# A change to a kernel

A Trainium2 kernel in raw Bass. Each change is traced through the code before it is run; then its result is given, and at the end why.

## The inputs

The reference program's inputs, by name, type and shape:

~~~text
L0_attn_x: float32 [4, 512, 128]
L0_attn_norm_w: float32 [128]
L0_attn_Wq: float32 [128, 128]
L0_attn_Wk: float32 [128, 128]
L0_attn_Wv: float32 [128, 128]
L0_attn_Wbeta: float32 [8, 128]
L0_attn_bbeta: float32 [8]
L0_attn_Wig: float32 [8, 128]
L0_attn_big: float32 [8]
L0_attn_Wog: float32 [8, 128]
L0_attn_bog: float32 [8]
L0_attn_Wout: float32 [128, 128]
L0_attn_bout: float32 [128]
L0_ffn_weight: float32 [128, 128]
L0_ffn_aux_weight1: float32 [128, 128]
L0_ffn_aux_weight2: float32 [128, 128]
L0_ffn_bias: float32 [128]
L1_attn_weight: float32 [2048, 128]
L1_ffn_router_w: float32 [128, 8]
L1_ffn_router_b: float32 [8]
L1_ffn_w1: float32 [8, 128, 512]
L1_ffn_b1: float32 [8, 512]
L1_ffn_w2: float32 [8, 512, 128]
L1_ffn_b2: float32 [8, 128]
L1_ffn_game_emb: float32 [8, 128]
L2_attn_w_qkv: float32 [128, 384]
L2_attn_wo: float32 [128, 128]
L2_attn_lambda_q1: float32 [8]
L2_attn_lambda_q2: float32 [8]
L2_attn_lambda_k1: float32 [8]
L2_attn_lambda_k2: float32 [8]
L2_attn_norm_w: float32 [16, 8]
L2_ffn_router_w: float32 [8, 128]
L2_ffn_w1: float32 [8, 128, 512]
L2_ffn_w2: float32 [8, 512, 128]
L3_attn_Wq: float32 [128, 128]
L3_attn_Wk: float32 [128, 128]
L3_attn_Wv: float32 [128, 128]
L3_attn_norm_w: float32 [8, 16]
L3_attn_Wo: float32 [128, 128]
L3_attn_bo: float32 [128]
L3_attn_diff_weight: float32 []
L3_ffn_gate_w: float32 [128, 8]
L3_ffn_w1: float32 [8, 128, 64]
L3_ffn_w2: float32 [8, 64, 128]
L3_ffn_w3: float32 [8, 128, 64]
~~~

## The kernel

This version passes the check below. Parts that the changes do not touch are left out, as marked.

~~~python
from contextlib import ExitStack
import numpy as np
import concourse.bass as bass
from concourse import mybir
F32 = mybir.dt.float32
BF16 = mybir.dt.bfloat16
ALU = mybir.AluOpType
ACT = mybir.ActivationFunctionType
AX = mybir.AxisListType.X
P = 128
B, L, C = 4, 512, 128
NT = B * L // P
TB = L // P
# ... lines 14 to 18 left out
NH0, DH0 = 8, 16
# ... lines 20 to 22 left out
class Signal:
    def __init__(self, nc, ctx, name):
        self.sem = ctx.enter_context(nc.semaphore(name))
        self.start = 0
    def at(self, n):
        return n + self.start
    def credit(self, eng):
        eng.sem_inc(self.sem, 1)
# ... lines 31 to 33 left out
class Chain:
    def __init__(self, eng, signal, base=0):
        self.eng, self.counted, self.base, self.n = eng, signal, base, 0
    def link(self, ins):
        self.n += 1
        ins.then_inc(self.counted.sem, 1)
        self.eng.wait_ge(self.counted.sem, self.counted.at(self.base + self.n))
# ... lines 41 to 63 left out
def constants():
# ... lines 65 to 75 left out
    sin = np.tile(np.concatenate([-np.sin(ang), np.sin(ang)], axis=1), (1, 2 * NH0)).astype(np.float32)
# ... lines 77 to 99 left out
class Kernel:
    def __init__(self, nc, ctx, a, out):
        self.nc, self.ctx, self.a, self.out = nc, ctx, a, out
        self.named = {}
        sb = self.sb
        self.X = sb("X", [P, NT, C])
        self.N = sb("N", [P, NT, C])
        self.nT = sb("nT", [P, NT * P])
        self.ident = sb("ident", [P, P])
        self.identb = sb("identb", [P, P], BF16)
        self.stats = sb("stats", [P, NT, 6])
        self.mv = sb("mv", [P, NT, 2])
        self.rs = sb("rs", [P, 4, NT])
        self.psum = ctx.enter_context(nc.psum_tensor("psum", [P, 8, 512], F32))
        self.banks = [self.psum[:, i, :] for i in range(8)]
        self.cw = sb("cw", [P, NT, E])
        self.rt = sb("rt", [P, 8, NT, E])
        self.prefer = sb("prefer", [P, E])
        self.loads = 0
    def sb(self, name, shape, dt=F32, ctx=None):
        return (ctx or self.ctx).enter_context(self.nc.sbuf_tensor(name, shape, dt))
# ... lines 121 to 124 left out
    def load(self):
# ... lines 126 to 128 left out
        with nc.Block() as block:
            @block.sync
            def _(sp):
                sp.dma_start(self.X[:], a["x"]).then_inc(loaded.sem, 16)
                sp.dma_start(self.ident[:], a["ident"]).then_inc(loaded.sem, 16)
                sp.dma_start(self.prefer[:], a["prefer"]).then_inc(loaded.sem, 16)
            @block.vector
            def _(dve):
                dve.wait_ge(loaded.sem, 48)
                dve.tensor_copy(self.identb[:], self.ident[:]).then_inc(made.sem, 1)
        loaded.passed(48)
        made.passed(1)
    def store(self):
        stored = self.semaphore_of("stored")
        with self.nc.Block() as block:
            @block.sync
            def _(sp):
                sp.dma_start(self.out, self.X[:]).then_inc(stored.sem, 16)
                sp.wait_ge(stored.sem, 16)
    def normalise(self, rms=False, sync=None):
        nc, X, N, nT, rs, mv = self.nc, self.X, self.N, self.nT, self.rs, self.mv
        step = self.semaphore_of("norm_step")
# ... lines 151 to 154 left out
        with nc.Block() as block:
# ... lines 156 to 158 left out
            def _(dve):
                ch = Chain(dve, step)
                for t in range(NT):
                    last = dve.bn_stats(self.stats[:, t, :], X[:, t, :])
# ... lines 163 to 166 left out
                dve.tensor_scalar(rs[:, 0, :], mv[:, :, 1], LN_EPS, None, ALU.add).then_inc(variance.sem, 1)
                dve.wait_ge(root.sem, root.at(1))
                ch.link(dve.reciprocal(rs[:, 2, :], rs[:, 1, :]))
                if rms:
                    ch.link(dve.tensor_tensor(rs[:, 3, :], mv[:, :, 1], rs[:, 2, :], ALU.mult))
                    ch.link(dve.tensor_tensor(rs[:, 3, :], rs[:, 3, :], rs[:, 2, :], ALU.mult))
                    dve.tensor_scalar(rs[:, 0, :], rs[:, 3, :], 1e-6, None, ALU.add).then_inc(variance.sem, 1)
# ... lines 174 to 176 left out
                for t in range(NT):
                    ins = dve.tensor_scalar(N[:, t, :], X[:, t, :], mv[:, t, 0:1], rs[:, 2, t:t + 1],
# ... lines 179 to 182 left out
            def _(act):
# ... lines 184 to 186 left out
                for b in range(B):
                    act.wait_ge(turned.sem, turned.at(b + 1))
                    act.activation(nT[:, b * L:(b + 1) * L], self.banks[b][:], ACT.Copy)
            @block.tensor
            def _(pe):
                for b in range(B):
                    pe.wait_ge(rows.sem, rows.at(b + 1))
                    for j in range(TB):
                        last = pe.transpose(self.banks[b][:, j * P:(j + 1) * P], N[:, b * TB + j, :], self.ident[:])
# ... lines 196 to 201 left out
    def ffn0(self):
        nc, a = self.nc, self.a
        wload = self.semaphore_of("ffn0_weights")
        first = wload.start == 0
# ... lines 206 to 220 left out
        w, banks, X, y = self.f0w, self.banks, self.X, self.f0y
        with nc.Block() as block:
            @block.tensor
            def _(pe):
# ... lines 225 to 230 left out
                for b in range(B):
                    for j in range(TB):
                        t = b * TB + j
                        last = pe.matmul(banks[b][:, j * P:(j + 1) * P], self.nT[:, t * P:(t + 1) * P],
# ... lines 235 to 237 left out
            def _(dve):
# ... lines 239 to 243 left out
                for b in range(B):
                    dve.wait_ge(lin.sem, lin.at(b + 1))
                    dve.tensor_tensor(y[:, b * TB:(b + 1) * TB, :], banks[b][:].rearrange("p (t c) -> p t c", t=TB),
                                      self.f0bias[:].unsqueeze(1).broadcast_to([P, TB, P]),
                                      ALU.add).then_inc(biased.sem, 1)
                for b in range(B):
                    dve.wait_ge(tanhed.sem, tanhed.at(b + 1))
                    s = slice(b * TB, (b + 1) * TB)
                    dve.scalar_tensor_tensor(out=X[:, s, :], in0=y[:, s, :], scalar=0.5, in1=X[:, s, :],
                                             op0=ALU.mult, op1=ALU.add)
            @block.scalar
            def _(act):
                for b in range(B):
                    act.wait_ge(biased.sem, biased.at(b + 1))
                    s = slice(b * TB, (b + 1) * TB)
# ... lines 259 to 263 left out
    def gla(self):
        nc, a, X, nT, banks, psum = self.nc, self.a, self.X, self.nT, self.banks, self.psum
        stage = ExitStack()
        def sb(name, shape, dt=F32):
            return self.sb(f"g_{name}", shape, dt, stage)
        W3 = 3 * C
        NG = 3 * NH0
        WA = sb("WA", [P, W3 + NG])
        NWC = sb("NWC", [P, 1])
        GB = sb("GB", [P, NG])
        WO = sb("WO", [P, C])
        BO = sb("BO", [P, C])
        COS = sb("COS", [P, TB * 2 * C])
        SIN = sb("SIN", [P, TB * 2 * C])
        UPTO = sb("UPTO", [P, P])
        AFTER = sb("AFTER", [P, P])
        FUT = sb("FUT", [P, L])
        FUTB = sb("FUTB", [P, L], BF16)
        HM = sb("HM", [P, NH0])
        BM = sb("BM", [P, P])
        ONES = sb("ONES", [P, P])
        MINUS = sb("MINUS", [P, P])
        Z = sb("Z", [P, 4, NT, NG])
        LS = sb("LS", [P, NT, NG])
        SG = sb("SG", [P, NT, 2 * NH0])
        EF = sb("EF", [P, NT, NH0])
        EE = sb("EE", [P, NT, NH0])
        EM = sb("EM", [P, NT, NH0])
        GV = sb("GV", [P, NT, NH0])
        GE = sb("GE", [P, NT, NH0])
        MD = sb("MD", [P, NT])
        HS = sb("HS", [P, 2, P])
# ... lines 296 to 307 stand in the diff
        YO = sb("YO", [P, 2, C])
        YT = sb("YT", [P, 2, C])
        UM = sb("UM", [P, C])
        M = sb("M", [P, B, C])
        loaded = self.semaphore_of("gla_load")
        arrays = [(WA, "gla_w"), (NWC, "gla_nw"), (GB, "gla_gb"), (WO, "gla_wo"), (BO, "gla_bo"), (COS, "cos"),
                  (SIN, "sin"), (UPTO, "upto"), (AFTER, "after"), (FUT, "future"), (HM, "headmask"),
                  (BM, "blockmask")]
        def load(sp):
            for dst, name in arrays:
                sp.dma_start(dst[:], a[name]).then_inc(loaded.sem, 16)
            sp.wait_ge(loaded.sem, 16 * len(arrays))
        self.normalise(rms=True, sync=load)
        names = "weighted gates logs exps sums sumexp step".split()
        loop_names = ("tile cumul expand proj expo decay rot vv qkT qkTc "
                 "sim attn mixed yo state yT yTc outp x rope ystep").split()
        S = {n: self.semaphore_of(f"gla_{n}") for n in names + loop_names}
        with nc.Block() as block:
            @block.gpsimd
            def _(pool):
                for n in loop_names:
                    S[n].credit(pool)
            @block.tensor
            def _(pe):
                pe.wait_ge(S["weighted"].sem, 1)
                for t in range(NT):
                    last = pe.matmul(banks[0][:, t * NG:(t + 1) * NG], nT[:, t * P:(t + 1) * P], WA[:, W3:W3 + NG],
# ... lines 335 to 337 left out
                for n, m in enumerate((UPTO, AFTER, ONES)):
                    last = pe.matmul(banks[1 + n][:, 0:NT * NH0], m[:], LS[:, :, 0:NH0], start=True, stop=True)
                last.then_inc(S["sums"].sem, 1)
            @block.scalar
            def _(act):
                act.wait_ge(S["logs"].sem, 1)
                act.activation(Z[:, 3], Z[:, 1], ACT.Exp, scale=-1.0).then_inc(S["exps"].sem, 1)
# ... lines 345 to 347 left out
                act.activation(SG[:], LS[:, :, NH0:NG], ACT.Exp)
                act.wait_ge(S["sums"].sem, 1)
                for n, e in enumerate((EF, EE, EM)):
                    last = act.activation(e[:], banks[1 + n][:, 0:NT * NH0].rearrange("p (t h) -> p t h", h=NH0),
                                          ACT.Exp)
                last.then_inc(S["sumexp"].sem, 1)
            @block.vector
            def _(dve):
                ch = Chain(dve, S["step"])
                dve.memset(ONES[:], 1.0)
                dve.memset(MINUS[:], -1.0)
                dve.memset(M[:], 0.0)
                dve.tensor_copy(FUTB[:], FUT[:])
                dve.tensor_scalar(WA[:], WA[:], NWC[:, 0:1], None, ALU.mult).then_inc(S["weighted"].sem, 1)
                dve.tensor_tensor(X[:], X[:], BO[:].unsqueeze(1).broadcast_to([P, NT, C]), ALU.add)
                dve.wait_ge(S["gates"].sem, 1)
                z, az, neg = Z[:, 0], Z[:, 1], Z[:, 2]
                ch.link(dve.tensor_tensor(z, banks[0][:, 0:NT * NG].rearrange("p (t g) -> p t g", g=NG),
                                          GB[:].unsqueeze(1).broadcast_to([P, NT, NG]), ALU.add))
                ch.link(dve.tensor_scalar(neg, z, -1.0, None, ALU.mult))
                dve.tensor_tensor(az, z, neg, ALU.max).then_inc(S["logs"].sem, 1)
                ch.link(dve.tensor_scalar(neg, neg, 0.0, None, ALU.max))
                dve.wait_ge(S["exps"].sem, 2)
                dve.scalar_tensor_tensor(out=LS[:], in0=neg, scalar=-1.0, in1=Z[:, 3], op0=ALU.mult,
                                         op1=ALU.subtract).then_inc(S["logs"].sem, 1)
                dve.wait_ge(S["sumexp"].sem, 1)
                ch.link(dve.tensor_scalar(GV[:], SG[:, :, 0:NH0], DH0 ** -0.5, None, ALU.mult))
                dve.tensor_tensor(GE[:], GV[:], EE[:], ALU.mult)
# ... lines 376 to 524 stand in the diff
        scored = self.semaphore_of("route_scored")
        step = self.semaphore_of("route_step")
        shifted = self.semaphore_of("route_shifted")
        powered = self.semaphore_of("route_powered")
        steps_seen = []
        s3 = [P, NT, E]
        def over(col):
            return col.unsqueeze(2).broadcast_to(s3)
        with nc.Block() as block:
            @block.gpsimd
            def _(pool):
                for s in counted:
                    if not s.start:
                        s.credit(pool)
            @block.tensor
            def _(pe):
                for t in range(NT):
                    last = pe.matmul(self.banks[0][:, t * E:(t + 1) * E], nT[:, t * P:(t + 1) * P], weights,
                                     start=True, stop=True)
                last.then_inc(scored.sem, 1)
            @block.scalar
            def _(act):
                if kind != 1:
                    act.wait_ge(shifted.sem, shifted.at(1))
                    act.activation(rt[:, 1], rt[:, 0], ACT.Exp).then_inc(powered.sem, 1)
            @block.vector
            def _(dve):
                ch = Chain(dve, step)
                logits = self.banks[0][:, 0:NT * E].rearrange("p (t e) -> p t e", e=E)
                v, e, best, tie, first = rt[:, 0], rt[:, 1], rt[:, 2], rt[:, 3], rt[:, 4]
                def best_of(values, into):
# ... lines 556 to 558 left out
                    ch.link(dve.tensor_tensor(tie, tie, self.prefer[:].unsqueeze(1).broadcast_to(s3), ALU.mult))
# ... lines 560 to 562 left out
                if kind == 1:
                    ch.link(dve.tensor_tensor(v, logits, bias.unsqueeze(1).broadcast_to(s3), ALU.add))
                    best_of(v, first)
                    dve.tensor_scalar(cw[:], first, 0.5, None, ALU.mult)
                else:
# ... lines 568 to 570 left out
                    ch.link(dve.tensor_reduce(best[:, :, 1], e, AX, ALU.add))
# ... lines 572 to 574 left out
                    ch.link(dve.scalar_tensor_tensor(out=v, in0=first, scalar=-4.0, in1=e, op0=ALU.mult, op1=ALU.add))
                    best_of(v, rt[:, 5])
                    ch.link(dve.tensor_tensor(first, first, rt[:, 5], ALU.add))
                    if kind == 3:
                        dve.tensor_tensor(cw[:], first, e, ALU.mult)
                    else:
                        ch.link(dve.tensor_tensor(first, first, e, ALU.mult))
                        ch.link(dve.tensor_reduce(best[:, :, 3], first, AX, ALU.add))
                        ch.link(dve.tensor_scalar(best[:, :, 4], best[:, :, 3], 1e-9, 2.0, ALU.add, ALU.mult))
# ... lines 584 to 591 left out
    def moe(self, kind):
        nc, a, X, nT, cw, banks = self.nc, self.a, self.X, self.nT, self.cw, self.banks
        rload = self.semaphore_of("moe_small")
        if rload.start == 0:
            self.mw1 = self.sb("mw1", [P, 2, HI])
            self.mw2 = self.sb("mw2", [P, 2, IT, P])
            self.mh = self.sb("mh", [P, 2, IT, L])
# ... lines 599 to 615 left out
        S = {n: self.semaphore_of(f"moe_{n}") for n in names}
# ... lines 617 to 620 left out
        def each_expert(eng, body):
            with eng.Fori(0, E // 2) as i:
                for p in range(2):
                    body(i, p)
        with nc.Block() as block:
            @block.sync
            def _(sp):
                def expert(i, p, e):
                    sp.dma_start(self.mw1[:, p, :], w1[bass.ds(e, 1)].rearrange("e p n -> p (e n)")
                                 ).then_inc(S[f"weights{p}"].sem, 16)
                    sp.dma_start(self.mw2[:, p].rearrange("p a b -> p (a b)"),
                                 w2[bass.ds(e, 1)].rearrange("e p n -> p (e n)")).then_inc(S[f"weights{p}"].sem, 16)
                for p in range(2):
                    expert(0, p, p)
                with sp.Fori(1, E // 2) as i:
# ... lines 636 to 639 left out
            def _(pe):
                def up(i, p, u):
                    n = (i * 2 + p) * U + u
                    for it in range(IT):
                        if u:
                            pe.wait_ge(S["gelu"].sem, n * IT + S["gelu"].at(it + 1 - IT))
                        pe.matmul(banks[it], self.mw1[:, p, it * P:(it + 1) * P], nT[:, u * L:(u + 1) * L],
# ... lines 647 to 658 left out
                def expert(i, p):
                    pe.wait_ge(S[f"weights{p}"].sem, i * 32 + S[f"weights{p}"].at(32))
                    if one:
                        for it in range(IT):
                            last = pe.matmul(banks[6][:, it:it + 1], self.mw1[:, p, it * P:(it + 1) * P],
                                             self.game[:, bass.ds(i * 2 + p, 1)], start=True, stop=True)
# ... lines 665 to 692 left out
            def _(dve):
                with dve.Fori(0, E // 2) as i:
                    ch = Chain(dve, S["step"], i * 2 * U)
                    for p in range(2):
                        e = i * 2 + p
                        if one:
                            dve.wait_ge(S["gamed"].sem, e + S["gamed"].at(1))
                            dve.scalar_tensor_tensor(
                                out=self.b1e[:, p, :], in0=banks[6][:, 0:IT], scalar=0.1,
                                in1=self.b1[:, bass.ds(e, 1), :].rearrange("p e n -> p (e n)"),
                                op0=ALU.mult, op1=ALU.add).then_inc(S["bias"].sem, 1)
# ... lines 704 to 728 left out
    def ffn3(self):
        nc, a, X, nT, cw, banks = self.nc, self.a, self.X, self.nT, self.cw, self.banks
# ... lines 731 to 750 left out
        S = {n: self.semaphore_of(f"f3_{n}") for n in names}
        self.route(3, self.f3r[:], None, [S["proj"], S["z"], S["x"]])
        n_, z, th, h, hT = self.f3n, self.f3z, self.f3t, self.f3h, self.f3hT
        M = NT // 2
# ... lines 755 to 758 left out
        def drive(eng, step):
            for s in range(2):
                step(s, s)
            with eng.Fori(1, M - 1) as i:
                for p in range(2):
                    step(i * 2 + p, p)
            for s in range(2):
                step(NT - 2 + s, s, last=s + 1)
        with nc.Block() as block:
            @block.gpsimd
            def _(pool):
                def stage_tile(t, p, first):
                    if not first:
                        pool.wait_ge(S["proj"].sem, t + S["proj"].at(-1))
                    pool.tensor_copy(n_[:, p, :], nT[:, bass.ds(t * P, P)]).then_inc(S["tile"].sem, 1)
# ... lines 774 to 779 left out
            def _(pe):
                def project(t, p, first=False):
# ... lines 782 to 786 left out
                    last.then_inc(S["proj"].sem, 1)
# ... lines 788 to 795 left out
                def step(t, p, last=0):
                    if not last:
                        project(t + 2, p)
                    pe.wait_ge(S["h"].sem, t + S["h"].at(1))
                    for it in range(IT):
                        turn = pe.transpose(banks[4 + p][:, it * P:(it + 1) * P], h[:, p, it * P:(it + 1) * P],
                                            self.ident[:])
                    turn.then_inc(S["turned"].sem, 1)
                    if not (isinstance(t, int) and t == 0):
                        down(t - 1, 1 - p, isinstance(t, int) and t <= 2)
# ... lines 806 to 810 left out
            def _(act):
# ... lines 812 to 815 left out
                def step(t, p, last=0):
                    if last < 2:
                        tanh(t + 1, 1 - p)
                    act.wait_ge(S["turned"].sem, t + S["turned"].at(1))
                    act.activation(hT[:, p, :], banks[4 + p], ACT.Copy).then_inc(S["hT"].sem, 1)
# ... lines 821 to 823 left out
            def _(dve):
                def hidden(t, p, first=False):
                    dve.wait_ge(S["proj"].sem, t + S["proj"].at(1))
# ... lines 827 to 839 left out
                def residual(t, p):
                    dve.wait_ge(S["out"].sem, t + S["out"].at(1))
                    xt = X[:, bass.ds(t, 1), :].rearrange("p o c -> p (o c)")
                    dve.tensor_tensor(xt, banks[6 + p][:, 0:P], xt, ALU.add).then_inc(S["x"].sem, 1)
                def step(t, p, last=0):
                    static = isinstance(t, int)
                    if last < 2:
                        hidden(t + 1, 1 - p, static and t == 0)
                    if not (static and t == 0):
                        residual(t - 1, 1 - p)
# ... lines 850 to 854 left out
    def attention(self, kind):
        nc, a, X, N, nT, psum, banks = self.nc, self.a, self.X, self.N, self.nT, self.psum, self.banks
# ... lines 857 to 859 left out
        GROUPS = 8
# ... lines 861 to 865 left out
        def sb(name, shape, dt=F32):
            return self.sb(f"{name}_{kind}", shape, dt, stage)
# ... lines 868 to 884 left out
        else:
# ... lines 886 to 895 left out
            WO = sb("WO", [P, C])
# ... lines 897 to 911 left out
        S = {n: self.semaphore_of(f"at_{n}") for n in names}
# ... lines 913 to 918 left out
        if kind != 1:
            with nc.Block() as block:
# ... lines 921 to 929 left out
                def _(act):
# ... lines 931 to 933 left out
                    if kind == 2:
                        act.wait_ge(S["fixed"].sem, S["fixed"].at(1))
                        act.activation(LD[:], LD[:], ACT.Exp).then_inc(S["vready"].sem, 1)
                @block.vector
                def _(dve):
# ... lines 939 to 941 left out
                    if kind == 2:
                        ch.link(dve.tensor_tensor(LSC[:], LAM[:, 0:2], LAM[:, 2:4], ALU.mult))
                        dve.tensor_reduce(LD[:], LSC[:], AX, ALU.add).then_inc(S["fixed"].sem, 1)
# ... lines 945 to 956 left out
        class Item:
            def __init__(self, G, b, off, first, last):
                self.real = not (first and b + off < 0) and not (last and b + off >= B)
                self.G, self.b = G + (b + off) // B, (b + off) % B
                self.p = self.b % 2
                self.first = first and b + off == 0
                self.first4 = first and b + off < B
            def count(self, name, per, done):
                v = self.G * (B * per) + (self.b * per + done + S[name].start)
                return v
        def drive(eng, step, before=None):
            if before:
                before()
            for b in range(B):
                step(0, b, True, False)
            with eng.Fori(1, GROUPS - 1) as G:
                for b in range(B):
                    step(G, b, False, False)
            for b in range(B):
                step(GROUPS - 1, b, False, True)
# ... lines 977 to 990 left out
        with nc.Block() as block:
            @block.sync
            def _(sp):
                def weights(G, first):
                    for s in range(2):
                        if not first:
                            sp.wait_ge(S["proj"].sem, Item(G, 0, 0, first, False).count("proj", 2, s - 1))
# ... lines 998 to 1002 left out
            def _(pool):
# ... lines 1004 to 1023 left out
                def step(G, b, first, last):
                    new = Item(G, b, 3, first, last)
                    if kind != 1:
                        it = Item(G, b, 0, first, last)
                        it.first_b1 = first and b <= 1
                        values(it)
                    if new.real:
                        if peaks and not new.first4:
                            pool.wait_ge(S["shifted"].sem, new.count("shifted", 1, -3))
                        if not peaks and not new.first4:
                            pool.wait_ge(S["score"].sem, new.count("score", T, -3 * T))
                        parts(new)
                drive(pool, step, start)
            @block.tensor
            def _(pe):
                def project(it, s):
# ... lines 1040 to 1043 left out
                    pe.matmul(banks[0], wst[:, s, :], nT[:, it.b * L:(it.b + 1) * L],
                              start=True, stop=True).then_inc(S["proj"].sem, 1)
# ... lines 1046 to 1055 left out
                def bank_free(entry, now, mid):
# ... lines 1057 to 1059 left out
                    if user != PLACE:
                        pe.wait_ge(S["exp"].sem, now.count("exp", T, user + 1 - (T if before else 0)))
                    elif before:
                        pe.wait_ge(S["shifted"].sem, now.count("shifted", 1, 1))
# ... lines 1064 to 1138 left out
                def step(G, b, first, last):
                    old, now, mid, nxt, new = (Item(G, b, o, first, last) for o in (-1, 0, 1, 2, 3))
                    for i in range(T):
                        if new.real and i == AT_FIRST:
                            project(new, 0)
                        if new.real and i == AT_SECOND:
                            project(new, 1)
                        score(now, i, mid)
                        if peaks and nxt.real:
                            peak(nxt, i)
                        if peaks and mid.real and i == AT_PLACE:
                            place(mid, now)
                        if old.real:
                            if kind == 1:
                                value(old, i)
                                if i == T - 2:
                                    gather(old, 0)
                                if i == T - 1:
                                    gather(old, 1)
                            else:
                                if i in AT_VALUE:
                                    value(old, AT_VALUE.index(i))
                                if i == AT_GATHER[0]:
                                    gather(old)
                drive(pe, step, start)
                end = Item(GROUPS - 1, B - 1, 0, False, True)
# ... lines 1165 to 1169 left out
            def _(act):
                act.preload_act_table(ACT.Exp)
                def high(it, s):
                    act.wait_ge(S["proj"].sem, it.count("proj", 2, s + 1))
                    act.activation(HIGH[:, s, :], banks[0], ACT.Copy).then_inc(S["high"].sem, 1)
# ... lines 1175 to 1184 left out
                def take(it):
# ... lines 1186 to 1188 left out
                    act.activation(OT[:], banks[2], ACT.Copy).then_inc(S["taken"].sem, 1)
# ... lines 1190 to 1193 left out
                def step(G, b, first, last):
                    old, now, new = (Item(G, b, o, first, last) for o in (-1, 0, 3))
                    now.second = first and b == 1
                    for i in range(T):
                        exp(now, i)
                        if new.real and i in (AT_FIRST, AT_SECOND):
                            high(new, int(i == AT_SECOND))
                        if kind != 1 and old.real and i == AT_TAKE:
                            take(old)
# ... lines 1203 to 1206 left out
            def _(dve):
                st, st2 = S["step"], S["pstep"]
                def rest(it, s):
# ... lines 1210 to 1212 left out
                    dve.scalar_tensor_tensor(out=REST[:, s, :], in0=HIGH[:, s, :], scalar=masks[:, 2 - 2 * s:3 - 2 * s],
                                             in1=banks[0], op0=ALU.mult, op1=ALU.add).then_inc(S["rest"].sem, 1)
# ... lines 1215 to 1236 left out
                    dve.wait_ge(st.sem, it.count("step", 1, 1))
                    dve.scalar_tensor_tensor(out=mid, in0=MAXI[:, it.p], scalar=-1.0, in1=hi, op0=ALU.mult,
                                             op1=ALU.subtract).then_inc(S["negated"].sem, 1)
                def shift(it):
                    dve.wait_ge(S["placed"].sem, it.count("placed", 1, 1))
                    dve.tensor_tensor(QM[:, it.p, :], score_bank(PLACE), QS[:, it.b, :], ALU.add).then_inc(S["shifted"].sem, 1)
# ... lines 1243 to 1261 left out
                def join(it, part=range(4)):
# ... lines 1263 to 1275 left out
                    if 2 in part:
                        dve.wait_ge(st2.sem, it.count("pstep", 3, 2))
                        dve.tensor_tensor(TMP[:], O.rearrange("p t s w -> p (t s) w")[:, :, 0:DV],
                                          INV[:].rearrange("p t s -> p (t s)").unsqueeze(2)
                                          .broadcast_to([P, TB * slots, DV]), ALU.mult).then_inc(st2.sem, 1)
                    if 3 in part:
                        dve.wait_ge(st2.sem, it.count("pstep", 3, 3))
                        dve.tensor_tensor(out.rearrange("p t (h d) -> p t h d", h=heads_g), both[:, :, :, 0, :],
                                          both[:, :, :, 1, :], ALU.add).then_inc(S["joined"].sem, 1)
# ... lines 1285 to 1297 left out
                def step(G, b, first, last):
                    old, now, mid, nxt, new = (Item(G, b, o, first, last) for o in (-1, 0, 1, 2, 3))
                    for i in range(T):
                        if peaks and nxt.real:
                            reduce(nxt, i)
                        if peaks and mid.real and i == 0:
                            negate(mid)
                        if peaks and i >= T - slots and new.real:
                            mask(new, [i - (T - slots)])
                        if peaks and i >= T - 2 and old.real:
                            join(old, [0] if i == T - 2 else [1])
                        if peaks and mid.real and i == AT_PLACE + 1:
                            shift(mid)
                        if new.real and i in (AT_FIRST + 1, AT_SECOND + 1):
                            rest(new, int(i == AT_SECOND + 1))
                        if kind == 1 and old.real:
                            if i == TB:
                                take(old, 0)
                    if kind == 1:
                        if old.real:
                            take(old, 1)
                            join1(old, 0)
                            join1(old, 1)
                        invert(now)
                        if new.real:
                            mask(new)
                        return
                    if old.real:
                        join(old, [2, 3])
                drive(dve, step, start)
                end = Item(GROUPS - 1, B - 1, 0, False, True)
# ... lines 1329 to 1358 left out
    def attention_out(self, kind, S, ON, NW, WO, MIX, BO, EX):
        nc, X, banks = self.nc, self.X, self.banks
        step, sqrt_in, sqrt_out = S["step"], S["negated"], S["placed"]
        ready, proj, turned, taken = S["shifted"], S["gathered"], S["value"], S["taken"]
# ... lines 1363 to 1365 left out
        G = 16 if kind == 2 else 1
# ... lines 1367 to 1369 left out
        with nc.Block() as block:
            @block.vector
            def _(dve):
# ... lines 1373 to 1377 left out
                dve.tensor_scalar(RM[:, 1, :], RM[:, 0, :], 1.0 / W, eps, ALU.mult, ALU.add).then_inc(sqrt_in.sem, 1)
# ... lines 1379 to 1395 left out
                for b in range(B):
                    dve.wait_ge(proj.sem, proj.at(b + 1))
# ... lines 1398 to 1406 left out
            def _(act):
                act.wait_ge(sqrt_in.sem, sqrt_in.at(1))
                act.activation(RM[:, 2, :], RM[:, 1, :], ACT.Sqrt).then_inc(sqrt_out.sem, 1)
                if kind == 3:
                    for b in range(B):
                        act.wait_ge(turned.sem, turned.at(b + 1))
                        act.activation(ONT[:, b * L:(b + 1) * L], banks[b], ACT.Copy).then_inc(taken.sem, 1)
            @block.tensor
            def _(pe):
# ... lines 1416 to 1421 left out
                for b in range(B):
# ... lines 1423 to 1427 left out
                    last.then_inc(proj.sem, 1)
# ... lines 1429 to 1487 left out
~~~

## The check

Each version is built for the chip and then run in the instruction-level simulator with its race detector on. The run must end, and the outputs must be finite and agree with the reference within bounds. A version can fail by a data race, a semaphore race, a deadlock, NaN or inf, wrong values, a read of memory that it has not written, or a refusal by the build. The simulator fills memory that was never written with NaN and refuses most reads of bytes that still belong to an earlier tile.

## Change 1, to the kernel above

~~~diff
--- before.py
+++ after.py
@@ -296,12 +296,12 @@
         CU = sb("CU", [P, 2, NH0, P])
         T1 = sb("T1", [P, 2 * C])
         T2 = sb("T2", [P, 2 * C])
-        QK = sb("QK", [P, 2, 2 * C])
+        QK = sb("QK", [P, B, 2 * C])
         QKT = sb("QKT", [P, 2, 2 * C])
         QX = sb("QX", [P, 2, NH0, P])
-        VG = sb("VG", [P, 2, C])
-        VE = sb("VE", [P, 2, C])
-        D = sb("D", [P, 2, NH0 * P])
+        VG = sb("VG", [P, B, C])
+        VE = sb("VE", [P, B, C])
+        D = sb("D", [P, B, NH0 * P])
         A = sb("A", [P, 2, NH0 * P])
         Y1 = sb("Y1", [P, C])
         Y2 = sb("Y2", [P, C])
@@ -376,149 +376,204 @@
                 ch.link(dve.tensor_tensor(Z[:, 0, :, 0:NH0], EM[:], HM[:].unsqueeze(1).broadcast_to([P, NT, NH0]),
                                           ALU.mult))
                 dve.tensor_reduce(MD[:], Z[:, 0, :, 0:NH0], AX, ALU.add)
-        def tile(ap, c, b):
-            return ap[:, bass.ds(c + b * TB, 1)]
-        def per_head(ap, c, b, w):
-            return tile(ap, c, b).rearrange("p o h -> p (o h)").unsqueeze(2).broadcast_to([P, NH0, w])
+        class Item:
+            def __init__(self, c, b, off=0, first=False, last=False):
+                k, self.b = (b + off) // B, (b + off) % B
+                self.real = not (first and b + off < 0) and not (last and b + off >= B)
+                self.n = c * B + (b + off)
+                self.p = self.b % 2
+                self.tile = c + (k + self.b * TB)
+                self.column = c * P + (k * P + self.b * L)
+                self.angles = c * (2 * C) + k * 2 * C
+        def need(eng, name, it, done):
+            if not (isinstance(it.n, int) and it.n + done <= 0):
+                eng.wait_ge(S[name].sem, it.n + S[name].at(done))
+        def drive(eng, step):
+            for b in range(B):
+                step(0, b, True, False)
+            with eng.Fori(1, TB - 1) as c:
+                for b in range(B):
+                    step(c, b, False, False)
+            for b in range(B):
+                step(TB - 1, b, False, True)
+        def per_head(ap, it, w):
+            return ap[:, bass.ds(it.tile, 1)].rearrange("p o h -> p (o h)").unsqueeze(2).broadcast_to([P, NH0, w])
+        end = Item(TB - 1, B - 1)
         with nc.Block() as block:
             @block.gpsimd
             def _(pool):
-                def early(c, b):
-                    p = b % 2
-                    pool.wait_ge(S["proj"].sem, S["proj"].at(c * B + max(b - 1, 0)))
-                    pool.tensor_copy(HS[:, p, :], nT[:, bass.ds(c * P + b * L, P)]).then_inc(S["tile"].sem, 1)
-                    pool.wait_ge(S["expo"].sem, S["expo"].at(c * B + max(b - 1, 0)))
-                    pool.tensor_tensor(CU[:, p], UPTO[:].unsqueeze(1).broadcast_to([P, NH0, P]),
-                                       per_head(LS[:, :, 0:NH0], c, b, P), ALU.mult).then_inc(S["cumul"].sem, 1)
-                with pool.Fori(0, TB) as c:
-                    early(c, 0)
-                    for b in range(B):
-                        if b + 1 < B:
-                            early(c, b + 1)
-                        p = b % 2
-                        pool.wait_ge(S["qkTc"].sem, S["qkTc"].at(c * B + b + 1))
-                        pool.tensor_tensor(QX[:, p], QKT[:, p, 0:P].unsqueeze(1).broadcast_to([P, NH0, P]),
-                                           HM[:].unsqueeze(2).broadcast_to([P, NH0, P]), ALU.mult
-                                           ).then_inc(S["expand"].sem, 1)
+                def stage_tile(it):
+                    need(pool, "proj", it, -1)
+                    pool.tensor_copy(HS[:, it.p, :], nT[:, bass.ds(it.column, P)]).then_inc(S["tile"].sem, 1)
+                    need(pool, "expo", it, -1)
+                    pool.tensor_tensor(CU[:, it.p], UPTO[:].unsqueeze(1).broadcast_to([P, NH0, P]),
+                                       per_head(LS[:, :, 0:NH0], it, P), ALU.mult).then_inc(S["cumul"].sem, 1)
+                def spread(it):
+                    need(pool, "qkTc", it, 1)
+                    pool.tensor_tensor(QX[:, it.p], QKT[:, it.p, 0:P].unsqueeze(1).broadcast_to([P, NH0, P]),
+                                       HM[:].unsqueeze(2).broadcast_to([P, NH0, P]), ALU.mult
+                                       ).then_inc(S["expand"].sem, 1)
+                def step(c, b, first, last):
+                    nxt, new = (Item(c, b, off, first, last) for off in (1, 3))
+                    if new.real:
+                        stage_tile(new)
+                    if nxt.real:
+                        spread(nxt)
+                for b in range(3):
+                    stage_tile(Item(0, b))
+                spread(Item(0, 0))
+                drive(pool, step)
             @block.tensor
             def _(pe):
-                def early(c, b):
-                    p = b % 2
-                    pe.wait_ge(S["tile"].sem, S["tile"].at(c * B + b + 1))
-                    pe.wait_ge(S["vv"].sem, S["vv"].at(c * B + b))
-                    pe.matmul(banks[0][:, 0:W3], HS[:, p, :], WA[:, 0:W3], start=True, stop=True
+                def early(it):
+                    need(pe, "tile", it, 1)
+                    need(pe, "vv", it, 0)
+                    pe.matmul(banks[0][:, 0:W3], HS[:, it.p, :], WA[:, 0:W3], start=True, stop=True
                               ).then_inc(S["proj"].sem, 1)
-                    pe.wait_ge(S["cumul"].sem, S["cumul"].at(c * B + b + 1))
-                    pe.wait_ge(S["decay"].sem, S["decay"].at(c * B + b))
+                    need(pe, "cumul", it, 1)
+                    need(pe, "decay", it, 0)
                     for s in range(2):
-                        h4 = CU[:, p, 4 * s:4 * s + 4, :].rearrange("p h t -> p (h t)")
+                        h4 = CU[:, it.p, 4 * s:4 * s + 4, :].rearrange("p h t -> p (h t)")
                         pe.matmul(banks[1 + s], ONES[:], h4, start=True, stop=False)
                         for h in range(4):
-                            pe.matmul(banks[1 + s][:, h * P:(h + 1) * P], CU[:, p, 4 * s + h, :], MINUS[:],
+                            pe.matmul(banks[1 + s][:, h * P:(h + 1) * P], CU[:, it.p, 4 * s + h, :], MINUS[:],
                                       start=False, stop=False)
                         last = pe.matmul(banks[1 + s], self.identb[:], FUTB[:], start=False, stop=True)
                     last.then_inc(S["expo"].sem, 1)
-                with pe.Fori(0, TB) as c:
-                    early(c, 0)
-                    for b in range(B):
-                        n = c * B + b
-                        if b + 1 < B:
-                            early(c, b + 1)
-                        p = b % 2
-                        pe.wait_ge(S["rot"].sem, S["rot"].at(n + 1))
-                        pe.wait_ge(S["yTc"].sem, S["yTc"].at(n))
-                        for s in range(2):
-                            last = pe.transpose(banks[3][:, s * P:(s + 1) * P], QK[:, p, s * P:(s + 1) * P], self.ident[:])
-                        last.then_inc(S["qkT"].sem, 1)
-                        pe.wait_ge(S["expand"].sem, S["expand"].at(n + 1))
-                        pe.wait_ge(S["attn"].sem, S["attn"].at(n))
-                        for s in range(2):
-                            last = pe.matmul(banks[4 + s], QKT[:, p, P:2 * P],
-                                             QX[:, p, 4 * s:4 * s + 4, :].rearrange("p h t -> p (h t)"),
-                                             start=True, stop=True)
-                        last.then_inc(S["sim"].sem, 1)
-                        pe.wait_ge(S["state"].sem, S["state"].at(n))
-                        pe.matmul(banks[6][:, 2 * C:3 * C], QK[:, p, C:2 * C], VE[:, p, :], start=True, stop=True)
-                        pe.matmul(banks[6][:, C:2 * C], QKT[:, p, 0:P], M[:, b, :], start=True, stop=True)
-                        pe.wait_ge(S["attn"].sem, S["attn"].at(n + 1))
-                        for h in range(NH0):
-                            s = slice(h * DH0, (h + 1) * DH0)
-                            last = pe.matmul(banks[6][:, s], A[:, p, h * P:(h + 1) * P], VG[:, p, s],
-                                             start=True, stop=True)
-                        last.then_inc(S["mixed"].sem, 1)
-                        pe.wait_ge(S["yo"].sem, S["yo"].at(n + 1))
-                        pe.transpose(banks[3][:, 3 * P:4 * P], YO[:, p, :], self.ident[:]).then_inc(S["yT"].sem, 1)
-                        pe.wait_ge(S["yTc"].sem, S["yTc"].at(n + 1))
-                        pe.wait_ge(S["x"].sem, S["x"].at(n))
-                        pe.matmul(banks[7][:, 0:C], YT[:, p, :], WO[:], start=True, stop=True).then_inc(S["outp"].sem, 1)
+                def turn(it):
+                    need(pe, "rot", it, 1)
+                    need(pe, "qkTc", it, 0)
+                    for s in range(2):
+                        last = pe.transpose(banks[3][:, s * P:(s + 1) * P], QK[:, it.b, s * P:(s + 1) * P], self.ident[:])
+                    last.then_inc(S["qkT"].sem, 1)
+                def sim(it):
+                    need(pe, "expand", it, 1)
+                    need(pe, "attn", it, 0)
+                    for s in range(2):
+                        last = pe.matmul(banks[4 + s], QKT[:, it.p, P:2 * P],
+                                         QX[:, it.p, 4 * s:4 * s + 4, :].rearrange("p h t -> p (h t)"),
+                                         start=True, stop=True)
+                    last.then_inc(S["sim"].sem, 1)
+                def mixed(it):
+                    need(pe, "state", it, 0)
+                    pe.matmul(banks[6][:, 2 * C:3 * C], QK[:, it.b, C:2 * C], VE[:, it.b, :], start=True, stop=True)
+                    pe.matmul(banks[6][:, C:2 * C], QKT[:, it.p, 0:P], M[:, it.b, :], start=True, stop=True)
+                    need(pe, "attn", it, 1)
+                    for h in range(NH0):
+                        s = slice(h * DH0, (h + 1) * DH0)
+                        last = pe.matmul(banks[6][:, s], A[:, it.p, h * P:(h + 1) * P], VG[:, it.b, s],
+                                         start=True, stop=True)
+                    last.then_inc(S["mixed"].sem, 1)
+                def turn_out(it):
+                    need(pe, "yo", it, 1)
+                    need(pe, "yTc", it, 0)
+                    pe.transpose(banks[3][:, 3 * P:4 * P], YO[:, it.p, :], self.ident[:]).then_inc(S["yT"].sem, 1)
+                def out(it):
+                    need(pe, "yTc", it, 1)
+                    need(pe, "x", it, 0)
+                    pe.matmul(banks[7][:, 0:C], YT[:, it.p, :], WO[:], start=True, stop=True).then_inc(S["outp"].sem, 1)
+                def step(c, b, first, last):
+                    old, now, nxt, new = (Item(c, b, off, first, last) for off in (-1, 0, 1, 2))
+                    sim(now)
+                    if old.real:
+                        turn_out(old)
+                    if new.real:
+                        early(new)
+                    if nxt.real:
+                        turn(nxt)
+                    if old.real:
+                        out(old)
+                    mixed(now)
+                early(Item(0, 0))
+                early(Item(0, 1))
+                turn(Item(0, 0))
+                drive(pe, step)
+                turn_out(end)
+                out(end)
             @block.scalar
             def _(act):
                 act.preload_act_table(ACT.Exp)
-                def early(c, b):
-                    p = b % 2
-                    act.wait_ge(S["expo"].sem, S["expo"].at(c * B + b + 1))
-                    act.wait_ge(S["attn"].sem, S["attn"].at(c * B + max(b - 1, 0)))
-                    act.activation(D[:, p, :], psum[:, 1:3, :].rearrange("p a n -> p (a n)"), ACT.Exp
+                def decay(it):
+                    need(act, "expo", it, 1)
+                    need(act, "attn", it, -3)
+                    act.activation(D[:, it.b, :], psum[:, 1:3, :].rearrange("p a n -> p (a n)"), ACT.Exp
                                    ).then_inc(S["decay"].sem, 1)
-                with act.Fori(0, TB) as c:
-                    early(c, 0)
-                    for b in range(B):
-                        n = c * B + b
-                        if b + 1 < B:
-                            early(c, b + 1)
-                        p = b % 2
-                        act.wait_ge(S["qkT"].sem, S["qkT"].at(n + 1))
-                        act.activation(QKT[:, p, :], banks[3][:, 0:2 * P], ACT.Copy).then_inc(S["qkTc"].sem, 1)
-                        act.wait_ge(S["yT"].sem, S["yT"].at(n + 1))
-                        act.activation(YT[:, p, :], banks[3][:, 3 * P:4 * P], ACT.Copy).then_inc(S["yTc"].sem, 1)
+                def take_qk(it):
+                    need(act, "qkT", it, 1)
+                    act.activation(QKT[:, it.p, :], banks[3][:, 0:2 * P], ACT.Copy).then_inc(S["qkTc"].sem, 1)
+                def take_y(it):
+                    need(act, "yT", it, 1)
+                    act.activation(YT[:, it.p, :], banks[3][:, 3 * P:4 * P], ACT.Copy).then_inc(S["yTc"].sem, 1)
+                def step(c, b, first, last):
+                    old, nxt, new = (Item(c, b, off, first, last) for off in (-1, 1, 2))
+                    if old.real:
+                        take_y(old)
+                    if new.real:
+                        decay(new)
+                    if nxt.real:
+                        take_qk(nxt)
+                decay(Item(0, 0))
+                decay(Item(0, 1))
+                take_qk(Item(0, 0))
+                drive(act, step)
+                take_y(end)
             @block.vector
             def _(dve):
-                def early(c, b):
-                    p = b % 2
-                    r = S["rope"]
-                    dve.wait_ge(S["proj"].sem, S["proj"].at(c * B + b + 1))
-                    dve.wait_ge(S["rot"].sem, S["rot"].at(c * B + b))
-                    dve.wait_ge(S["mixed"].sem, S["mixed"].at(c * B + max(b - 1, 0)))
+                def early(it):
+                    need(dve, "proj", it, 1)
+                    need(dve, "rot", it, 0)
                     qk = banks[0][:, 0:2 * C].rearrange("p (g i d) -> p g i d", i=2, d=DH0 // 2)
                     t2 = T2[:].rearrange("p (g i d) -> p g i d", i=2, d=DH0 // 2)
-                    sin = SIN[:, bass.ds(c * 2 * C, 2 * C)].rearrange("p (g i d) -> p g i d", i=2, d=DH0 // 2)
-                    dve.tensor_tensor(T1[:], banks[0][:, 0:2 * C], COS[:, bass.ds(c * 2 * C, 2 * C)], ALU.mult)
+                    angles = bass.ds(it.angles, 2 * C)
+                    sin = SIN[:, angles].rearrange("p (g i d) -> p g i d", i=2, d=DH0 // 2)
+                    dve.tensor_tensor(T1[:], banks[0][:, 0:2 * C], COS[:, angles], ALU.mult)
                     dve.tensor_tensor(t2[:, :, 0, :], qk[:, :, 1, :], sin[:, :, 0, :], ALU.mult)
-                    dve.tensor_tensor(t2[:, :, 1, :], qk[:, :, 0, :], sin[:, :, 1, :], ALU.mult).then_inc(r.sem, 1)
+                    dve.tensor_tensor(t2[:, :, 1, :], qk[:, :, 0, :], sin[:, :, 1, :], ALU.mult
+                                      ).then_inc(S["rope"].sem, 1)
                     v = banks[0][:, 2 * C:W3].rearrange("p (h d) -> p h d", h=NH0)
-                    dve.tensor_tensor(VG[:, p].rearrange("p (h d) -> p h d", h=NH0), v, per_head(GV, c, b, DH0), ALU.mult)
-                    dve.tensor_tensor(VE[:, p].rearrange("p (h d) -> p h d", h=NH0), v, per_head(GE, c, b, DH0),
+                    dve.tensor_tensor(VG[:, it.b].rearrange("p (h d) -> p h d", h=NH0), v, per_head(GV, it, DH0),
+                                      ALU.mult)
+                    dve.tensor_tensor(VE[:, it.b].rearrange("p (h d) -> p h d", h=NH0), v, per_head(GE, it, DH0),
                                       ALU.mult).then_inc(S["vv"].sem, 1)
-                    dve.wait_ge(r.sem, r.at(c * B + b + 1))
-                    dve.tensor_tensor(QK[:, p, :], T1[:], T2[:], ALU.add).then_inc(S["rot"].sem, 1)
-                with dve.Fori(0, TB) as c:
-                    ch = Chain(dve, S["ystep"], c * 2 * B)
-                    early(c, 0)
-                    for b in range(B):
-                        n = c * B + b
-                        if b + 1 < B:
-                            early(c, b + 1)
-                        p = b % 2
-                        dve.wait_ge(S["sim"].sem, S["sim"].at(n + 1))
-                        dve.wait_ge(S["decay"].sem, S["decay"].at(n + 1))
-                        dve.tensor_tensor(A[:, p, :], psum[:, 4:6, :].rearrange("p a n -> p (a n)"), D[:, p, :],
-                                          ALU.mult).then_inc(S["attn"].sem, 1)
-                        dve.wait_ge(S["mixed"].sem, S["mixed"].at(n + 1))
-                        dve.wait_ge(S["state"].sem, S["state"].at(n))
-                        dve.wait_ge(S["yo"].sem, S["yo"].at(n))
-                        y1, y2 = Y1[:].rearrange("p (h d) -> p h d", h=NH0), Y2[:].rearrange("p (h d) -> p h d", h=NH0)
-                        dve.tensor_tensor(UM[:], banks[6][:, 2 * C:3 * C], BM[:], ALU.mult)
-                        ch.link(dve.tensor_tensor(y1, banks[6][:, C:2 * C].rearrange("p (h d) -> p h d", h=NH0),
-                                                  per_head(EF, c, b, DH0), ALU.mult))
-                        ch.link(dve.tensor_tensor(Y2[:], banks[6][:, 0:C], Y1[:], ALU.add))
-                        dve.tensor_tensor(YO[:, p].rearrange("p (h d) -> p h d", h=NH0), y2,
-                                          per_head(SG[:, :, NH0:2 * NH0], c, b, DH0), ALU.mult).then_inc(S["yo"].sem, 1)
-                        dve.scalar_tensor_tensor(out=M[:, b, :], in0=M[:, b, :],
-                                                 scalar=MD[:, bass.ds(c + b * TB, 1)], in1=UM[:],
-                                                 op0=ALU.mult, op1=ALU.add).then_inc(S["state"].sem, 1)
-                        dve.wait_ge(S["outp"].sem, S["outp"].at(n + 1))
-                        xt = tile(X, c, b).rearrange("p o c -> p (o c)")
-                        dve.tensor_tensor(xt, banks[7][:, 0:C], xt, ALU.add).then_inc(S["x"].sem, 1)
+                    need(dve, "rope", it, 1)
+                    dve.tensor_tensor(QK[:, it.b, :], T1[:], T2[:], ALU.add).then_inc(S["rot"].sem, 1)
+                def decayed(it):
+                    need(dve, "sim", it, 1)
+                    need(dve, "decay", it, 1)
+                    dve.tensor_tensor(A[:, it.p, :], psum[:, 4:6, :].rearrange("p a n -> p (a n)"), D[:, it.b, :],
+                                      ALU.mult).then_inc(S["attn"].sem, 1)
+                def gated(it):
+                    need(dve, "mixed", it, 1)
+                    need(dve, "state", it, 0)
+                    need(dve, "yo", it, 0)
+                    ch = Chain(dve, S["ystep"], it.n * 2)
+                    y1, y2 = Y1[:].rearrange("p (h d) -> p h d", h=NH0), Y2[:].rearrange("p (h d) -> p h d", h=NH0)
+                    dve.tensor_tensor(UM[:], banks[6][:, 2 * C:3 * C], BM[:], ALU.mult)
+                    ch.link(dve.tensor_tensor(y1, banks[6][:, C:2 * C].rearrange("p (h d) -> p h d", h=NH0),
+                                              per_head(EF, it, DH0), ALU.mult))
+                    ch.link(dve.tensor_tensor(Y2[:], banks[6][:, 0:C], Y1[:], ALU.add))
+                    dve.tensor_tensor(YO[:, it.p].rearrange("p (h d) -> p h d", h=NH0), y2,
+                                      per_head(SG[:, :, NH0:2 * NH0], it, DH0), ALU.mult).then_inc(S["yo"].sem, 1)
+                    dve.scalar_tensor_tensor(out=M[:, it.b, :], in0=M[:, it.b, :], scalar=MD[:, bass.ds(it.tile, 1)],
+                                             in1=UM[:], op0=ALU.mult, op1=ALU.add).then_inc(S["state"].sem, 1)
+                def residual(it):
+                    need(dve, "outp", it, 1)
+                    xt = X[:, bass.ds(it.tile, 1)].rearrange("p o c -> p (o c)")
+                    dve.tensor_tensor(xt, banks[7][:, 0:C], xt, ALU.add).then_inc(S["x"].sem, 1)
+                def step(c, b, first, last):
+                    old, now, new = (Item(c, b, off, first, last) for off in (-1, 0, 2))
+                    if old.real:
+                        gated(old)
+                    decayed(now)
+                    if new.real:
+                        early(new)
+                    if old.real:
+                        residual(old)
+                early(Item(0, 0))
+                early(Item(0, 1))
+                drive(dve, step)
+                gated(end)
+                residual(end)
         stage.close()
     def route(self, kind, weights, bias, counted):
         nc, nT, rt, cw = self.nc, self.nT, self.rt, self.cw
~~~

### Trace

1. Hunks in order.
 - Allocation: `QK`, `VG`, `VE`, `D` go from 2 slots to `B` = 4.
 - Helpers: `tile` and the old `per_head` go; `Item`, `need`, `drive`, a new `per_head` and `end` arrive.
 - Pool: `stage_tile` runs three tiles ahead and `spread` one (HS, CU, QX; sems tile, cumul, expand).
 - PE: `early` +2, `turn` +1, `sim` and `mixed` 0, `turn_out` and `out` -1 (banks 0 to 7).
 - ACT: `decay` +2, `take_qk` +1, `take_y` -1 (banks 1 to 3).
 - DVE: `early` +2, `decayed` 0, `gated` and `residual` -1 (banks 0, 4 to 7).

2. Indices. With B = TB = 4, `k = (b + off) // B`. Item(1,0,-1) gives k = -1, b = 3, n = 3, tile = 1-1+12 = 12, column = 128-128+1536, angles = 0. That is chunk 0 of batch 3, correct. Item(2,3,2) gives k = 1, b = 1, n = 13, tile = 3+4 = 7, correct. Item(0,0,-1) and Item(3,3,1) are not `real`. The loop `Fori(1, TB - 1)` covers c = 1, 2, and static trips cover 0 and 3, so 16 tiles run once each.

3. Space. Growth is QK 2048 + VG 1024 + VE 1024 + D 8192 = 12288 bytes per partition. E, HI and IT are in unseen lines, so the total cannot be formed; the printed gla buffers come to roughly 90 KiB.

4. Waits that `need` omits. It skips when n + done <= 0, where no earlier user exists. The old code waited for zero there. The body of `credit` may continue into lines left out; `at` is used in the same form as before, so counts are read relative to the start.

5. Does the start deadlock? Pool stages 0 and 1 freely; stage 2 waits proj 1 and expo 1, which PE's early(0) gives after tile 1 and cumul 1. PE early(1) needs vv 1 (DVE early(0)) and decay 1 (ACT decay(0)). turn(0) needs rot 1. ACT decay(1) needs expo 2, then take_qk(0). Pool spread(0) needs qkTc 1, PE sim(0) needs expand 1. Step 0 proceeds: early(2) needs tile 3, vv 2, cumul 3, decay 2, all from prologues; turn(1) needs rot 2 and qkTc 1; mixed(0) needs attn 1, from decayed(0) after sim(0).

6. Middle trip n = 5. PE: sim(5) wants expand 6, attn 5; turn_out(4) wants yo 5 from gated(4), which wants mixed 5 from PE step 4. early(7) wants tile 8 (pool step 4), vv 7 and decay 7 (DVE and ACT step 4). out(4) wants yTc 5, first in ACT step 5, and x 4 from residual(3), fed by out(3) in PE step 4. mixed(5) wants state 5 and attn 6. DVE early(7) wants proj 8, issued before out(4), so residual(4) comes last without a cycle. At n = 15, `new` and `nxt` are absent, and the tails serve item 15. No cycle is left.

7. SBUF reuse.
 - QK, VE, VG: early(n+2) overwrites slot n-2. DVE has passed gated(n-1), hence mixed n, and PE matmuls finish in order, so mixed(n-2) and turn(n-2) are done.
 - D: decay(m) waits attn m-3, which is the read of tile m-4.
 - QKT: take_qk(n+1) waits qkT n+2; turn(n+1) stands behind mixed(n-1) on PE, and spread(n-1) fed sim(n-1).
 - QX: spread(n+1) follows qkTc n+2, so sim(n-1) is done.
 - A, YO, YT: the waits on sim(n), mixed(n) and yT n+1 each lie behind the PE reader of tile n-2.
 - T1, T2: `need(dve, "rot", it, 0)`. Y1, Y2, UM: `yo` and `state`.

8. PSUM banks. Bank 0 is held by vv, banks 1 and 2 by decay, 4 and 5 by attn, 6 by state, 7 by x. Bank 3 has two tenants: q,k transposes in columns 0 to 255 and the output transpose in 384 to 511.

9. Does ACT read one tenant of bank 3 while PE writes the other? First pair: turn_out(n-1) against take_qk(n). sim(n) before it waited expand n+1, which pool raises only after qkTc n+1. This pair is ordered.

10. Second pair: turn(n+1) against take_y(n-1). PE issues turn_out(n-1), early(n+2), turn(n+1), and only then out(n-1), whose `need(pe, "yTc", it, 1)` is the wait for take_y(n-1). turn itself has `need(pe, "rot", it, 1)` and `need(pe, "qkTc", it, 0)`. For n = 5: rot 7 comes from DVE step 4, qkTc 6 from ACT step 4, and early(7)'s decay 7 from ACT step 4. take_y(4) opens ACT step 5. Nothing orders it before turn(6). The removed line, `pe.wait_ge(S["yTc"].sem, S["yTc"].at(n))` ahead of the old transposes, did order this pair.

11. Does the overlap really happen? In middle trips early(n+2) puts thirteen matmuls between, which likely lets take_y finish. At n = 14, Item 16 is not real, so PE runs sim(14), turn_out(13), turn(15) with no gap. rot 16 came in DVE step 13, before gated(13) gave yo 14; qkTc 15 was passed before sim(14). Thus turn(15) is already free when yT 14 is raised, and ACT starts reading columns 384 to 511 of bank 3 as PE writes columns 0 to 255. The columns are disjoint, but all partitions and the bank are shared. The Trainium skill on PSUM says TensorE writing and ScalarE reading one bank and quadrant together is a collision even at disjoint columns, and is to be guarded by bank, not address.

12. Remaining places. The operand kinds are unchanged: pool touches only SBUF, and DVE takes at most one PSUM tensor. M is written after mixed and read after state. residual(n-1) touches a tile of X that no other engine uses.

13. Weighing. Counts, slots and indices hold. The one fault is bank 3: turn(15) beside take_y(13), unordered and nearly simultaneous, with the same pair unordered on other trips. If the detector judged by bytes alone the values would come out right, which leaves a real chance of a pass. By bank, the forecast is a PSUM conflict.

Verdict before the run: it fails with a data race (chance of passing: 36 in 100).

### Result

The version failed with a data race.

~~~text
PsumBankConflict: PSUM bank conflict (core 0): PE WRITE(psum) and the earlier Activation READ(psum) both use PSUM bank 3, partitions 0-31, and nothing orders them: the earlier instruction is Activation instruction #27 and engine PE is only synchronized with Activation instructions through #26.
Prior Instruction I-1178 : ACT Activation wait:S[gla_yT]>=2 out=[dt.float32@g_YT_set:[[256, 128], [1, 128]]] in=[dt.float32@psum_set+1920:[[4096, 128], [1, 128]], 0, 1, 0] func=ActivationFunctionType.Copy  update:S[gla_yTc]++1
Current Instruction I-727 :  PE Matmult wait:S[gla_qkTc]>=3 out=[dt.float32@psum_set+1536:[[4096, 128], [1, 128]]] in=[dt.float32@ident_set:[[128, 128], [1, 128]], dt.float32@g_QK_set+512:[[1024, 128], [1, 128]]] start_tensor_calc=True stop_tensor_calc=True is_transpose=True tile_size=(128, 128) tile_position=(0, 0) 
~~~

## Trying a fix

Step 10 found this pair. PE's `gla_qkTc>=3`, with `QK` at +512, is turn(2); ACT's `gla_yT>=2` is take_y(0), instruction #27, one past #26. `turn` must wait for take_y of tile n-2: `yTc` at -1, without moving `out`.

~~~diff
--- before.py
+++ after.py
@@ -444,4 +444,5 @@
                     need(pe, "rot", it, 1)
                     need(pe, "qkTc", it, 0)
+                    need(pe, "yTc", it, -1)
                     for s in range(2):
                         last = pe.transpose(banks[3][:, s * P:(s + 1) * P], QK[:, it.b, s * P:(s + 1) * P], self.ident[:])
~~~

turn(m) now waits for m-1 increments of `yTc`, so take_y(m-2) has left bank 3; m = 0 and 1 have no earlier reader and skip the wait. turn_out(m-2) stands earlier on PE, and take_y(m-2) opens ACT step m-1 after take_qk(m-1), already fed, so no cycle forms. Only ACT raises `yTc`, and no space is added. The other banks and slots recount as ordered. A fault hidden behind this one remains the main risk. Chance of passing: 90 in 100.

The patched version passed the check.

The run confirms the added wait; the patched version was not run on a chip. It cures the fault, giving up the overlap of `turn` with `take_y` two tiles back and keeping the rest of the pipelining. "Only ACT raises `yTc`" is too wide: `S[n].credit(pool)` raised it once in an earlier block, which changes no order here.

## Why change 1 failed

The rule comes from the Trainium skill's PSUM page: two engines are kept apart by bank and quadrant, not by columns. Before the change, PE waited for `yTc` at n + 1 before its output matmul, and at n before the q,k transposes of tile n, so no q,k transpose could start beside the copy of an output transpose. On a chip (not run) an overlap raises `PSUM_COLLISION` and can corrupt the read.

The trace in hindsight. The forecast was right, and for the right cause. Step 10 decided it: it found that the `yTc` wait for `take_y(n-1)` stands only in `out`, after `turn`. The `yTc` wait in `turn_out` covers only the tile before.

Recounted: 12288 bytes of growth, thirteen matmuls in `early`, and tile 7 for Item(2,3,2) all hold.

The message names the pair at trip n = 1. Step 11 looked for real overlap at n = 14. Its "which likely lets take_y finish" is a timing guess that orders nothing. The result settles the doubt of step 13: the checker reported the bank and partitions although the columns are disjoint.

The pass of the patched version, whose counts and slots are otherwise the same, supports steps 5 to 7. Step 3 formed no total, since part of it stands in unseen lines, and step 4 rested on the unprinted rest of `Signal`. Its sentence "The old code waited for zero there" is false for `decay` of tiles 2 and 3: the old code waited there for `attn` at 1 and 2, since `D` had two slots. With four slots these tiles have no earlier user, so the skip is safe.

To carry over. When a loop is software-pipelined and two engines use the same bank and quadrant of PSUM, at whatever columns, check for every pair of their accesses, reads against reads included, that a wait or a chain of waits still orders the two in the new issue order. A wait that now stands after the access it used to guard no longer guards it.
